# A change to a kernel

A Trainium2 kernel in raw Bass. Each change is traced through the code before it is run; then its result is given, and at the end why.

## The inputs

The reference program's inputs, by name, type and shape:

~~~text
x: float32 [16, 512, 128]
adj: float32 [512, 512]
L0_gnn_Wg0: float32 [128, 128]
L0_gnn_bg0: float32 [128]
L0_gnn_Wg1: float32 [128, 128]
L0_gnn_bg1: float32 [128]
L0_gnn_Wih: float32 [4, 512, 128]
L0_gnn_Whh: float32 [4, 512, 128]
L0_gnn_bih: float32 [4, 512]
L0_gnn_bhh: float32 [4, 512]
L1_gnn_alpha_train: float32 [512]
L1_gnn_w: float32 [128, 128]
L1_gnn_d: float32 [128]
L1_gnn_fc_in_w: float32 [128, 128]
L1_gnn_fc_in_b: float32 [128]
L2_gnn_W1: float32 [128, 128]
L2_gnn_b1: float32 [128]
L2_gnn_W2: float32 [128, 128]
L2_gnn_b2: float32 [128]
L3_gnn_W_lin: float32 [128, 128]
L3_gnn_W_val: float32 [128, 128]
L3_gnn_a: float32 [4, 32]
L3_gnn_W_out: float32 [128, 128]
L3_gnn_src: int32 [256]
L3_gnn_dst: int32 [256]
~~~

## The kernel

This version passes the check below. Parts that the changes do not touch are left out, as marked.

~~~python
from contextlib import ExitStack
import concourse.bass as bass
import numpy as np
from concourse import mybir
F32 = mybir.dt.float32
I32 = mybir.dt.int32
ALU = mybir.AluOpType
ACT = mybir.ActivationFunctionType
AX = mybir.AxisListType
ds = bass.ds
P = 128
N = 512
C = N // P
B = 16
D = 128
TINY = 1e-30
HOUSE = N - 2
class Link:
    def __init__(self, eng, sem, lag=0):
        self.eng, self.sem, self.lag, self.n = eng, sem, lag, 0
    def __call__(self, ins):
        self.n += 1
        ins.then_inc(self.sem, 1)
        if self.n > self.lag:
            self.eng.wait_ge(self.sem, self.n - self.lag)
    def flush(self):
        self.eng.wait_ge(self.sem, self.n)
    def now(self, ins):
        self.n += 1
        ins.then_inc(self.sem, 1)
        self.flush()
    def restart(self):
        self.eng.sem_clear(self.sem)
        self.n = 0
def magnitude(dve, out, x):
    return dve.scalar_tensor_tensor(out=out, in0=x, scalar=-1.0, in1=x, op0=ALU.mult, op1=ALU.max)
def take(eng, sem, n=1):
    eng.wait_ge(sem, n)
    eng.sem_inc(sem, -n)
def allocators(nc, ctx):
    def sb(name, shape, dt=F32):
        return ctx.enter_context(nc.sbuf_tensor(name, shape, dt))
    def ps(name, shape, dt=F32):
        return ctx.enter_context(nc.psum_tensor(name, shape, dt))
    def sem(name):
        return ctx.enter_context(nc.semaphore(name))
    return sb, ps, sem
def laplacian(nc, k, adj):
    with ExitStack() as ctx:
        sb, ps, sem = allocators(nc, ctx)
        sums = sb("sums", [P, 8, C])
# ... lines 52 to 59 left out
        root_ready = sem("root_ready")
        diag_ready = sem("diag_ready")
        row_ready = sem("row_ready")
        dve_link = sem("lap_dve_link")
# ... lines 64 to 66 left out
        def _(sp):
            sp.dma_start(k.adj[:], adj.rearrange("(c p) m -> p c m", p=P)).then_inc(adj_loaded, 16)
        @block.gpsimd
        def _(pool):
            link = Link(pool, pool_link)
            link(pool.memset(k.ones[:], 1.0))
            pool.affine_select(out=k.ident[:], in_=k.ones[:], compare_op=ALU.is_equal, fill=0.0, base=0,
                               pattern=[[-1, P]], channel_multiplier=1).then_inc(consts, 1)
            pool.iota(k.iota[:], pattern=[[1, N]], base=0, channel_multiplier=0,
                      allow_small_or_imprecise_dtypes=True).then_inc(consts, 1)
            pool.iota(k.node[:], pattern=[[P, C]], base=0, channel_multiplier=1,
                      allow_small_or_imprecise_dtypes=True).then_inc(consts, 1)
        @block.tensor
        def _(pe):
# ... lines 81 to 90 left out
            for c in range(C):
                last = pe.matmul(dinv_row[:, c * P:(c + 1) * P], k.ones[:], dsel[:, c, :], start=True, stop=True)
            last.then_inc(row_ready, 1)
        @block.scalar
        def _(act):
            act.wait_ge(deg_ready, 1)
            act.activation(sums[:, 5, :], sums[:, 4, :], ACT.Sqrt).then_inc(root_ready, 1)
        @block.vector
        def _(dve):
# ... lines 100 to 117 left out
            dve.tensor_scalar(deg, deg, 1.0, None, ALU.add).then_inc(deg_ready, 1)
            dve.wait_ge(root_ready, 1)
            link(dve.reciprocal(inv, root))
            link(dve.tensor_tensor(inv, inv, deg, ALU.mult))
# ... lines 122 to 125 left out
            for c in range(C):
                dve.tensor_scalar(dsel[:, c, :], k.ident[:], inv[:, c:c + 1], None, ALU.mult).then_inc(diag_ready, 1)
            link(dve.tensor_tensor(k.neg[:], k.adj[:], k.adj_t[:], ALU.add))
            link(dve.tensor_scalar(tmp, good, -1.0, 1.0, ALU.mult, ALU.add))
            link(dve.tensor_scalar(inv, inv, 0.5, None, ALU.mult))
            dve.wait_ge(row_ready, 1)
            for c in range(C):
                link(dve.scalar_tensor_tensor(out=k.neg[:, c, :], in0=k.neg[:, c, :], scalar=inv[:, c:c + 1],
# ... lines 134 to 138 left out
NB = 32
def tridiagonal(nc, k):
    with ExitStack() as ctx:
        sb, ps, sem = allocators(nc, ctx)
        A = sb("A", [P, C, N])
        below = sb("below", [P, C, N])
        first = sb("first", [P, C, N])
        x = sb("x", [P, C, 2])
        v = sb("v", [P, C])
        vw = sb("vw", [P, C, 2 * NB])
        wv = sb("wv", [P, C, 2 * NB])
        prod = sb("prod_vw", [P, C, 2 * NB])
        corr = sb("corr", [P, C])
        prod2 = sb("prod2_vw", [P, C, 2 * NB])
        corr2 = sb("corr2", [P, C])
        p = sb("p", [P, C])
        tp = sb("tp", [P, C])
        root = sb("root", [P, 1])
        tiny = sb("tiny", [P, 1])
        sc = sb("sc", [P, 8])
        pick = sb("pick", [P, 1])
        vw_t = sb("vw_t", [2 * NB, N])
        wv_t = sb("wv_t", [2 * NB, N])
        change = ps("change", [P, C, N])
        row_sums = ps("row_sums", [P, N])
        coef = ps("coef", [P, 2 * NB])
        product = ps("product", [P, C])
        row_k, sums, dot = row_sums[:, 0:2 * NB], row_sums[:, 128:130], row_sums[:, 256:257]
        set_up = sem("set_up")
        panel_clear = sem("panel_clear")
        pick_ready = sem("pick_ready")
        first_ready = sem("first_ready")
        row_ready = sem("row_ready2")
        x_ready = sem("x_ready")
        sums_ready = sem("sums_ready")
        root_ready = sem("root_ready2")
        v_ready = sem("v_ready")
        coef_ready = sem("coef_ready")
        product_ready = sem("product_ready")
        tau_ready = sem("tau_ready")
        p_ready = sem("p_ready")
        corrected = sem("corrected")
        dot_ready = sem("dot_ready")
        v_spread = sem("v_spread")
        w_ready = sem("w_ready")
        turned_ready = sem("turned_ready")
        sides_ready = sem("sides_ready")
        change_ready = sem("change_ready")
        dve_link = sem("tri_dve_link")
        act_link = sem("tri_act_link")
        pool_link = sem("tri_pool_link")
        block = ctx.enter_context(nc.Block())
        sgn, q, nb, half, tau, tau2, hk = (sc[:, i:i + 1] for i in range(7))
        def panels(eng, panel):
            for c0 in range(C):
                whole = P // NB - (c0 == C - 1)
                with eng.Fori(0, whole) as i:
                    panel(c0, i * NB + c0 * P, NB)
            panel(C - 1, N - NB, HOUSE - (N - NB))
        def flat(ap):
            return ap.rearrange("p c o -> p (c o)")
        @block.gpsimd
        def _(pool):
            link = Link(pool, pool_link)
            link(pool.memset(below[:], 1.0))
            link(pool.affine_select(out=first[:], in_=below[:], compare_op=ALU.is_equal, fill=0.0, base=-1,
                                    pattern=[[P, C], [-1, N]], channel_multiplier=1))
            pool.affine_select(out=below[:], in_=below[:], compare_op=ALU.is_gt, fill=0.0, base=0,
                               pattern=[[P, C], [-1, N]], channel_multiplier=1).then_inc(set_up, 1)
            for t, value in ((k.refl, 0.0), (k.tau, 0.0), (k.off, 0.0), (tiny, TINY)):
                pool.memset(t[:], value).then_inc(set_up, 1)
        @block.tensor
        def _(pe):
            def panel(c0, base, steps):
                o = c0 * P
                take(pe, panel_clear)
                with pe.Fori(0, steps) as _:
                    take(pe, pick_ready)
                    pe.matmul(row_k, pick[:].broadcast_to([P, P]), wv[:, c0, :], start=True, stop=True)\
                        .then_inc(row_ready, 1)
                    take(pe, first_ready)
                    take(pe, x_ready)
                    for c in range(c0, C):
                        last = pe.matmul(sums, x[:, c, 0:1].broadcast_to([P, P]), x[:, c, :], start=(c == c0),
                                         stop=(c == C - 1))
                    last.then_inc(sums_ready, 1)
                    take(pe, v_ready)
                    for c in range(c0, C):
                        last = pe.matmul(coef[:], v[:, c:c + 1].broadcast_to([P, P]), wv[:, c, :], start=(c == c0),
                                         stop=(c == C - 1))
                    last.then_inc(coef_ready, 1)
                    for r in range(c0, C):
                        for c in range(c0, C):
                            last = pe.matmul(product[:, r:r + 1], A[:, c, r * P:(r + 1) * P], v[:, c:c + 1],
                                             start=(c == c0), stop=(c == C - 1))
                    last.then_inc(product_ready, 1)
                    take(pe, p_ready)
                    for c in range(c0, C):
                        last = pe.matmul(dot, v[:, c:c + 1].broadcast_to([P, P]), p[:, c:c + 1], start=(c == c0),
                                         stop=(c == C - 1))
                    last.then_inc(dot_ready, 1)
                    take(pe, w_ready)
                for i, t in enumerate((vw, wv)):
                    for c in range(c0, C):
                        last = pe.transpose(change[0:2 * NB, i, c * P:(c + 1) * P], t[:, c, :], k.ident[:])
                last.then_inc(turned_ready, 2)
                take(pe, sides_ready, 2)
                for r in range(c0, C):
                    last = pe.matmul(change[:, r, o:N], vw_t[:, r * P:(r + 1) * P], wv_t[:, o:N], start=True, stop=True)
                last.then_inc(change_ready, 1)
            panels(pe, panel)
            pe.wait_ge(set_up, 6)
            for c in range(C):
                pe.matmul(change[:, 0, c * P:(c + 1) * P], k.ones[:], first[:, c, 0:P], start=True, stop=True)
            pe.matmul(change[:, 1, 0:P], k.ones[:], first[:, 0, P:2 * P], start=True, stop=True).then_inc(set_up, 1)
        @block.scalar
        def _(act):
            link = Link(act, act_link)
            act.wait_ge(set_up, 5)
            def panel(c0, base, steps):
                with act.Fori(0, steps) as j:
                    row = base + j
                    act.copy(pick[:], k.ident[:, ds(row - c0 * P, 1)]).then_inc(pick_ready, 1)
                    act.copy(x[:, c0:C, 1:2], first[:, c0:C, ds(row, 1)]).then_inc(first_ready, 1)
                    take(act, sums_ready)
                    act.activation(root[:], sums[:, 0:1], ACT.Sqrt, bias=tiny[:]).then_inc(root_ready, 1)
                    take(act, tau_ready)
                    link(act.activation(k.off[:, ds(row, 1)], nb, ACT.Copy, scale=-1.0))
                    link(act.copy(k.tau[:, ds(row, 1)], tau))
                    link(act.copy(k.refl[:, c0:C, ds(row, 1)], v[:, c0:C].unsqueeze(2)))
                    take(act, corrected)
                    link(act.copy(wv[:, c0:C, ds(j + NB, 1)], v[:, c0:C].unsqueeze(2)))
                    act.copy(vw[:, c0:C, ds(j, 1)], v[:, c0:C].unsqueeze(2)).then_inc(v_spread, 1)
                    link.restart()
                take(act, turned_ready)
                act.copy(wv_t[:, c0 * P:N], change[0:2 * NB, 1, c0 * P:N]).then_inc(sides_ready, 1)
            panels(act, panel)
        @block.vector
        def _(dve):
            link = Link(dve, dve_link)
            dve.wait_ge(set_up, 5)
            link(dve.tensor_scalar(A[:], k.neg[:], -1.0, None, ALU.mult))
            link(dve.memset(v[:], 0.0))
            link(dve.memset(vw[:], 0.0))
            link(dve.memset(wv[:], 0.0))
            link.restart()
            def panel(c0, base, steps):
                n = C - c0
                o = c0 * P
                xs, vs, live = x[:, c0:C, 0], v[:, c0:C], vw[:, c0:C, :]
                dve.nop().then_inc(panel_clear, 1)
                with dve.Fori(0, steps) as j:
                    row = base + j
                    take(dve, row_ready)
                    link(dve.tensor_tensor(prod[:, c0:C, :], live, row_k.unsqueeze(1).broadcast_to([P, n, 2 * NB]), ALU.mult))
                    link(dve.tensor_reduce(corr[:, c0:C], prod[:, c0:C, :], AX.X, ALU.add))
                    link(dve.tensor_tensor(xs, flat(A[:, c0:C, ds(row, 1)]), corr[:, c0:C], ALU.subtract))
                    dve.tensor_tensor(xs, xs, flat(below[:, c0:C, ds(row, 1)]), ALU.mult).then_inc(x_ready, 1)
                    square, alpha = sums[:, 0:1], sums[:, 1:2]
                    take(dve, root_ready)
                    dve.tensor_scalar(sgn, alpha, 0.0, 0.5, ALU.is_ge, ALU.subtract).then_inc(dve_link, 1)
                    dve.reciprocal(q, root[:]).then_inc(dve_link, 1)
                    link.n += 2
                    dve.wait_ge(dve_link, link.n)
                    link(dve.tensor_scalar(q, q, square, root[:], ALU.mult, ALU.add))
                    link(dve.tensor_tensor(nb, q, sgn, ALU.mult))
                    dve.scalar_tensor_tensor(out=vs, in0=flat(first[:, c0:C, ds(row, 1)]), scalar=nb, in1=xs,
                                             op0=ALU.mult, op1=ALU.add).then_inc(v_ready, 1)
                    link(dve.tensor_scalar(half, alpha, nb, square, ALU.mult, ALU.add))
                    link(dve.tensor_scalar(half, half, TINY, None, ALU.max))
                    link(dve.reciprocal(tau, half))
                    dve.scalar_tensor_tensor(out=tau2, in0=tau, scalar=-0.5, in1=tau, op0=ALU.mult,
                                             op1=ALU.mult).then_inc(tau_ready, 1)
                    take(dve, coef_ready)
                    link(dve.tensor_tensor(prod2[:, c0:C, :], live, coef[:].unsqueeze(1).broadcast_to([P, n, 2 * NB]), ALU.mult))
                    link(dve.tensor_reduce(corr2[:, c0:C], prod2[:, c0:C, :], AX.X, ALU.add))
                    take(dve, product_ready)
                    dve.tensor_tensor(p[:, c0:C], product[:, c0:C], corr2[:, c0:C], ALU.subtract).then_inc(dve_link, 1)
                    link.n += 1
                    dve.wait_ge(dve_link, link.n)
                    dve.nop().then_inc(p_ready, 1)
                    dve.nop().then_inc(corrected, 1)
                    link(dve.scalar_tensor_tensor(out=tp[:, c0:C], in0=p[:, c0:C], scalar=tau,
                                                  in1=flat(below[:, c0:C, ds(row, 1)]), op0=ALU.mult, op1=ALU.mult))
                    take(dve, v_spread)
                    take(dve, dot_ready)
                    link(dve.tensor_tensor(hk, dot, tau2, ALU.mult))
                    for t, col in ((wv, j), (vw, j + NB)):
                        last = dve.scalar_tensor_tensor(out=flat(t[:, c0:C, ds(col, 1)]), in0=vs, scalar=hk,
                                                        in1=tp[:, c0:C], op0=ALU.mult, op1=ALU.add)
                        last.then_inc(dve_link, 1)
                        link.n += 1
                    dve.wait_ge(dve_link, link.n)
                    dve.nop().then_inc(w_ready, 1)
                    link.restart()
                take(dve, turned_ready)
                dve.tensor_copy(vw_t[:, o:N], change[0:2 * NB, 0, o:N]).then_inc(sides_ready, 1)
                take(dve, change_ready)
                link(dve.tensor_tensor(A[:, c0:C, o:N], A[:, c0:C, o:N], change[:, c0:C, o:N], ALU.subtract))
                link(dve.memset(vw[:], 0.0))
                link(dve.memset(wv[:], 0.0))
                link.restart()
            panels(dve, panel)
            for c in range(C):
                link(dve.tensor_tensor(first[:, c, 0:P], A[:, c, c * P:(c + 1) * P], k.ident[:], ALU.mult))
            link(dve.tensor_scalar(first[:, 0, P:2 * P], k.ident[:], A[:, C - 1, N - 2:N - 1], None, ALU.mult))
            dve.nop().then_inc(set_up, 1)
            dve.wait_ge(set_up, 7)
            link(dve.tensor_copy(k.diag[:], change[:, 0, :]))
            link(dve.tensor_copy(k.off[:, N - 2:N - 1], change[:, 1, P - 1:P]))
ROUNDS = 7
CUTS = 15
BLOCK = 8
SPLITS = (N // 32, N // 16, N // 8, N // 4, N // 2)
def eigenvalues(nc, k):
    L = C * CUTS
    H = N // 2
    BF16 = mybir.dt.bfloat16
    EXPONENT, TOP = 0x7F800000, 0x7F000000
    with ExitStack() as ctx:
        sb, ps, sem = allocators(nc, ctx)
# ... lines 360 to 370 left out
        prod = sb("prod", [P, 2, 2, BLOCK, L])
# ... lines 372 to 389 left out
        dve_link = sem("eig_dve_link")
        block = ctx.enter_context(nc.Block())
        flat = cut[:].rearrange("p g j -> p (g j)")
        @block.gpsimd
        def _(pool):
            pool.nop().then_inc(poly_free, 2)
            with pool.Fori(0, ROUNDS * H // BLOCK // 2) as _:
                for b in range(2):
                    take(pool, poly_full)
                    take(pool, prod_free)
                    pool.tensor_tensor(prod[:, b], poly[:, b, :, 1:BLOCK + 1, :], poly[:, b, :, 2:BLOCK + 2, :],
                                       ALU.mult).then_inc(prod_full, 1)
                    pool.drain().then_inc(poly_free, 1)
        @block.scalar
        def _(act):
            act.nop().then_inc(prod_free, 2)
            with act.Fori(0, ROUNDS * H // BLOCK // 2) as _:
                for b in range(2):
                    take(act, prod_full)
                    take(act, sign_free)
                    act.activation(sign[:, b], prod[:, b], ACT.Sign).then_inc(sign_full, 1)
                    act.drain().then_inc(prod_free, 1)
        @block.tensor
        def _(pe):
            pe.nop().then_inc(sign_free, 2)
            pe.wait_ge(set_up, 2)
            with pe.Fori(0, ROUNDS) as _:
# ... lines 417 to 427 left out
        def _(dve):
            link = Link(dve, dve_link)
            dve.memset(zero[:], 0.0).then_inc(set_up, 1)
            dve.tensor_copy(identb[:], k.ident[:]).then_inc(set_up, 1)
            link(dve.tensor_copy(rows[:, 0, :], k.diag[:, 0:H]))
            link(dve.tensor_copy(rows[:, 1, :], k.diag[:, H:N][:, ::-1]))
# ... lines 434 to 447 left out
            link(dve.tensor_scalar(need[:], k.node[:], -2.0, float(N), ALU.mult, ALU.add))
            dve.nop().then_inc(total_clear, 1)
            take(dve, poly_free)
            link.restart()
            pair = Link(dve, dve_link, lag=1)
            with dve.Fori(0, ROUNDS) as _:
# ... lines 454 to 460 left out
                with dve.Fori(0, H // BLOCK // 2) as i:
                    for b in range(2):
# ... lines 463 to 471 left out
                        pair.flush()
                        dve.nop().then_inc(poly_full, 1)
                        newest = poly[:, b, :, BLOCK:BLOCK + 2, :]
                        pair.now(dve.tensor_scalar(size2[:], newest.bitcast(I32), EXPONENT, None, ALU.bitwise_and))
# ... lines 476 to 495 left out
                link(dve.tensor_reduce(count[:], total[:].rearrange("p (s l) -> p l s", l=L), AX.X, ALU.add))
                dve.nop().then_inc(total_clear, 1)
                link(dve.tensor_tensor(count[:], count[:], m[0], ALU.add))
                link(dve.tensor_tensor(fewer[:], count[:].rearrange("p (g j) -> p g j", g=C),
# ... lines 500 to 506 left out
def vectors(nc, k):
    with ExitStack() as ctx:
        sb, _, sem = allocators(nc, ctx)
# ... lines 510 to 518 left out
        root = sb("vroot", [P, C])
        s = sb("s", [P, 24, C])
        one = sb("one", [P, 16])
        root_ready = sem("vroot_ready")
# ... lines 523 to 525 left out
        dve_link = sem("vec_dve_link")
        block = ctx.enter_context(nc.Block())
        @block.gpsimd
        def _(pool):
            pool.wait_ge(top_ready, 1)
            pool.partition_all_reduce(one[:, 1:2], one[:, 0:1], P, bass.bass_isa.ReduceOp.max).then_inc(tops_ready, 1)
        @block.scalar
        def _(act):
            act.wait_ge(norm_ready, 1)
            act.activation(root[:], norm[:], ACT.Sqrt).then_inc(root_ready, 1)
        @block.vector
        def _(dve):
# ... lines 538 to 589 left out
            link(dve.tensor_tensor(gam[:], k.vec[:], k.vec[:], ALU.mult))
            dve.tensor_reduce(norm[:], gam[:], AX.X, ALU.add).then_inc(norm_ready, 1)
            dve.tensor_copy(one[:, 0:1], k.lam[:, C - 1:C]).then_inc(top_ready, 1)
            dve.wait_ge(root_ready, 1)
            link(dve.reciprocal(norm[:], root[:]))
            dve.wait_ge(tops_ready, 1)
# ... lines 596 to 598 left out
            def join(m, c):
                link(dve.tensor_scalar(se, k.off[:, m - 1:m], 0.0, 2.0, ALU.is_ge, ALU.mult))
                link(dve.tensor_scalar(se, se, -1.0, None, ALU.add))
                link(dve.tensor_tensor(ae, se, k.off[:, m - 1:m], ALU.mult))
                link(dve.tensor_tensor(a, k.vec[:, :, m - 1], norm[:], ALU.mult))
                link(dve.tensor_tensor(b, k.vec[:, :, m], norm[:], ALU.mult))
                link(dve.tensor_scalar(b, b, se, None, ALU.mult))
                link(dve.tensor_tensor(c, a, b, ALU.add))
                link(dve.tensor_tensor(d, a, b, ALU.subtract))
            def signs(out, x, factor=1.0):
                link(dve.tensor_scalar(out, x, 0.0, 2.0 * factor, ALU.is_ge, ALU.mult))
                link(dve.tensor_scalar(out, out, -factor, None, ALU.add))
# ... lines 611 to 644 left out
def back_transform(nc, k):
    LEVELS = 7
    with ExitStack() as ctx:
        sb, ps, sem = allocators(nc, ctx)
# ... lines 649 to 660 left out
        dve_link = sem("bt_dve_link")
        block = ctx.enter_context(nc.Block())
        @block.gpsimd
        def _(pool):
            pool.affine_select(out=upper[:], in_=k.ones[:], compare_op=ALU.is_gt, fill=0.0, base=0,
                               pattern=[[1, P]], channel_multiplier=-1).then_inc(consts, 1)
# ... lines 667 to 669 left out
            def mine(last):
                turn[0] += 1
                last.then_inc(pe_done, 1)
                pe.wait_ge(dve_done, turn[0])
# ... lines 674 to 712 left out
        def _(dve):
            turn = [0]
            def theirs():
                turn[0] += 1
                dve.wait_ge(pe_done, turn[0])
            def done():
                dve.drain().then_inc(dve_done, 1)
# ... lines 720 to 762 left out
            done()
def load(nc, k, ins):
    with ExitStack() as ctx:
        sb, ps, sem = allocators(nc, ctx)
# ... lines 767 to 769 left out
        square = sb("square", [P, 4, D])
# ... lines 771 to 778 left out
        def _(sp):
            for c in range(C):
                sp.dma_start(k.x[:, c], ins["x"][:, c * P:(c + 1) * P, :].rearrange("b p d -> p b d")).then_inc(k.x_loaded, 16)
            sp.wait_ge(k.x_loaded, 16 * C)
        @block.scalar
        def _(act):
            def get(to, name, view):
                act.dma_start(to, view(ins[name])).then_inc(loaded, 16)
            get(wih[:], "L0_gnn_Wih", lambda w: w.rearrange("s (g r) d -> r (s g) d", r=P))
            get(whh[:], "L0_gnn_Whh", lambda w: w.rearrange("s (g r) d -> r (s g) d", r=P))
            for i, name in enumerate(("L1_gnn_w", "L3_gnn_W_lin", "L3_gnn_W_val", "L3_gnn_W_out")):
                get(square[:, i, :], name, lambda w: w)
            for i, name in enumerate(("L0_gnn_Wg0", "L0_gnn_Wg1", "L2_gnn_W1", "L2_gnn_W2", "L1_gnn_fc_in_w")):
                get(k.w[:, i, :], name, lambda w: w)
            act.wait_ge(loaded, 16 * 11)
        @block.gpsimd
        def _(pool):
            pool.dma_start(stack[0:16, :], ins["L0_gnn_bih"].rearrange("s (g r) -> (s g) r", r=P)).then_inc(vec, 16)
            pool.dma_start(stack[16:32, :], ins["L0_gnn_bhh"].rearrange("s (g r) -> (s g) r", r=P)).then_inc(vec, 16)
            for i, name in enumerate(("L2_gnn_b1", "L1_gnn_fc_in_b", "L1_gnn_d")):
                pool.dma_start(stack[32 + i:33 + i, :], ins[name].rearrange("(o r) -> o r", o=1)).then_inc(vec, 16)
            pool.dma_start(stack[35:36, :], ins["L3_gnn_a"].rearrange("(o h) j -> o (h j)", o=1)).then_inc(vec, 16)
            for i, name in enumerate(("L0_gnn_bg0", "L0_gnn_bg1", "L2_gnn_b2")):
                pool.dma_start(k.rows[:, i, :], ins[name].rearrange("(o r) -> o r", o=1)).then_inc(vec, 16)
            pool.dma_start(k.alpha[:], ins["L1_gnn_alpha_train"].rearrange("(o n) -> o n", o=1)
                           .broadcast_to([P, N])).then_inc(vec, 16)
            for i, name in enumerate(("L3_gnn_src", "L3_gnn_dst")):
                pool.dma_start(k.edge_row[:, i, :], ins[name].rearrange("(o e) -> o e", o=1)
                               .broadcast_to([P, E])).then_inc(vec, 16)
            pool.wait_ge(vec, 16 * 12)
            pool.nop().then_inc(pool_link, 1)
        @block.tensor
        def _(pe):
# ... lines 812 to 821 left out
            for i in range(4):
                pe.transpose(area[:, 0, i * P:(i + 1) * P], square[:, i, :], k.ident[:])
            pe.transpose(area[:, 1, 0:36], stack[0:36, :], k.ident[0:36, 0:36]).then_inc(turned, 1)
        @block.vector
        def _(dve):
            for j, to in enumerate((k.wih_t, k.whh_t)):
                dve.wait_ge(turned, j + 1)
                dve.tensor_copy(to[:], area[:].rearrange("p s (g r) -> p (s g) r", r=P)).then_inc(used, 1)
            dve.wait_ge(turned, 3)
            dve.tensor_copy(k.sq_t[:], area[:, 0, :].rearrange("p (i m) -> p i m", m=P)).then_inc(used, 1)
            dve.tensor_copy(k.cols[:], area[:, 1, 0:36]).then_inc(used, 1)
            dve.wait_ge(used, 4)
            dve.tensor_tensor(k.gate_bias[:], k.cols[:, 0:16], k.cols[:, 16:32], ALU.add).then_inc(used, 1)
            dve.wait_ge(used, 5)
def graph_conv(nc, k):
    with ExitStack() as ctx:
        sb, ps, sem = allocators(nc, ctx)
# ... lines 839 to 907 left out
        def _(act):
            for i in range(B + 3):
                b = i - 1
                if 0 <= b < B:
                    act.wait_ge(ready[1], b + 1)
                    if b >= 2:
                        act.wait_ge(ready[2], b - 1)
                    act.activation(hidden[:, b % 2, :], bank[1][:, b % 2, :], ACT.Relu).then_inc(done[1], 1)
                b = i - 3
                if 0 <= b < B:
                    act.wait_ge(ready[3], b + 2)
                    act.activation(k.h[:, b, :], bank[3][:, b % 2, :], ACT.Relu).then_inc(done[3], 1)
def lstms(nc, k):
    with ExitStack() as ctx:
        sb, ps, sem = allocators(nc, ctx)
# ... lines 923 to 934 left out
        dve_link = sem("lstm_dve_link")
        block = ctx.enter_context(nc.Block())
        plan = [(s, max(1, min(s, 4) if s != 3 else 2), N // s) for s in range(1, 5)]
        FUNCS = (ACT.Sigmoid, ACT.Sigmoid, ACT.Tanh, ACT.Sigmoid)
        def windows(s, nb, nw, i, slot, t):
            return k.h[:, ds(i * (2 * nb) + slot * nb, nb), t:t + s * (nw - 1) + 1:s]
# ... lines 941 to 1018 left out
        _, ps, sem = allocators(nc, ctx)
# ... lines 1020 to 1024 left out
        def _(pe):
            for b in range(B):
                if b >= 4:
                    pe.wait_ge(used, b - 3)
                for c in range(C):
                    last = pe.transpose(bank[:, b % 4, c * P:(c + 1) * P], k.h[:, b, c * P:(c + 1) * P], k.ident[:])
                last.then_inc(ready, 1)
        @block.vector
        def _(dve):
            for b in range(B):
                dve.wait_ge(ready, b + 1)
                xb = k.x[:, :, b, :]
                dve.tensor_tensor(xb, xb, bank[:, b % 4, :].rearrange("p (c d) -> p c d", d=D), ALU.add)\
                    .then_inc(used, 1)
def layer_norm(nc, k, tag, out=None):
    R = C * B
    with ExitStack() as ctx:
        sb, _, sem = allocators(nc, ctx)
        mean = sb("mean" + tag, [P, R])
        var = sb("var" + tag, [P, R])
        root = sb("root" + tag, [P, R])
# ... lines 1046 to 1049 left out
        root_ready = sem("root_ready" + tag)
        stored = sem("stored" + tag)
        dve_link = sem("ln_dve" + tag)
        block = ctx.enter_context(nc.Block())
        @block.scalar
        def _(act):
            for c in range(C):
                act.wait_ge(centred, c + 1)
                act.activation(sq[:, c], k.x[:, c], ACT.Square).then_inc(squared, 1)
            act.wait_ge(var_ready, 1)
            act.activation(root[:], var[:], ACT.Sqrt).then_inc(root_ready, 1)
# ... lines 1061 to 1079 left out
        def _(sp):
            if out is not None:
                for c in range(C):
                    sp.wait_ge(dve_link, 3 * C + 2 + c)
                    sp.dma_start(out[:, c * P:(c + 1) * P, :].rearrange("b p d -> p b d"), k.x[:, c]).then_inc(stored, 16)
                sp.wait_ge(stored, 16 * C)
def turn_x(nc, k):
    with ExitStack() as ctx:
        _, ps, sem = allocators(nc, ctx)
# ... lines 1089 to 1094 left out
        def _(pe):
            for b in range(B):
                if b >= 4:
                    pe.wait_ge((used_dve, used_act)[b % 2], (b - 4) // 2 + 1)
                for c in range(C):
                    last = pe.transpose(bank[:, b % 4, c * P:(c + 1) * P], k.x[:, c, b, :], k.ident[:])
                last.then_inc(ready, 1)
        @block.vector
        def _(dve):
            for b in range(0, B, 2):
                dve.wait_ge(ready, b + 1)
                dve.tensor_copy(k.h[:, b, :], bank[:, b % 4, :]).then_inc(used_dve, 1)
        @block.scalar
        def _(act):
            for b in range(1, B, 2):
                act.wait_ge(ready, b + 1)
                act.copy(k.h[:, b, :], bank[:, b % 4, :]).then_inc(used_act, 1)
STEPS = 8
def diffusion(nc, k):
    dt = 1.0 / STEPS
    from math import comb
    with ExitStack() as ctx:
        sb, ps, sem = allocators(nc, ctx)
        S = sb("S", [P, C, N])
        half = sb("half", [P, N])
        keep = sb("keep", [P, N])
        scaled = sb("scaled_w", [P, D])
        W = sb("W", [P, D])
# ... lines 1123 to 1128 left out
        M = q
# ... lines 1130 to 1132 left out
        dve_link = sem("df_dve")
# ... lines 1134 to 1136 left out
        G = B // 4
# ... lines 1138 to 1175 left out
            def evacuate(buf, j, add=False):
                nt, g = j % C, j // C
                take(dve, full[0])
                view = bank[:, j % 8, :].rearrange("p (b d) -> p b d", d=D)
                to = k.x[:, nt, g * 4:g * 4 + 4, :] if add else acc[:, buf, nt, g * 4:g * 4 + 4, :]
                if add:
                    dve.tensor_tensor(to, to, view, ALU.add).then_inc(free[0], 1)
                else:
                    dve.tensor_copy(to, view).then_inc(free[0], 1)
# ... lines 1185 to 1197 left out
            def evacuate(buf, j):
                nt, g = j % C, j // C
                take(act, full[1])
                act.copy(acc[:, buf, nt, g * 4:g * 4 + 4, :], bank[:, j % 8, :].rearrange("p (b d) -> p b d", d=D))\
                    .then_inc(free[1], 1)
# ... lines 1203 to 1255 left out
        sb, ps, sem = allocators(nc, ctx)
# ... lines 1257 to 1326 left out
        def _(act):
            for b in range(B):
                act.wait_ge(ready[1], b + 1)
                if b >= 2:
                    act.wait_ge(ready[2], b - 1)
                act.activation(hid[:, b % 2, :], bank[1][:, b % 2, :], ACT.Relu, bias=k.cols[:, 32:33])\
                    .then_inc(done[1], 1)
E = 256
HEADS = 4
EC = E // P
def attention(nc, k):
    DH = D // HEADS
    with ExitStack() as ctx:
        sb, ps, sem = allocators(nc, ctx)
# ... lines 1341 to 1369 left out
        dve_link = sem("at_link")
# ... lines 1371 to 1373 left out
        def _(pool):
            pool.memset(a_cols[:], 0.0).then_inc(pool_done, 1)
# ... lines 1376 to 1378 left out
            def theirs():
                turn[0] += 1
                pe.wait_ge(dve_done, turn[0])
            def mine(last):
                last.then_inc(pe_done, 1)
# ... lines 1384 to 1466 left out
        def _(act):
            act.wait_ge(to_act, 1)
            act.activation(log_row[:], tmp[:, 0, :], ACT.Ln).then_inc(act_done, 1)
            act.wait_ge(to_act, 2)
            act.activation(score[:], top[:], ACT.Exp).then_inc(act_done, 1)
# ... lines 1472 to 1475 left out
            def theirs():
                turn[0] += 1
                dve.wait_ge(pe_done, turn[0])
            def mine():
                dve.drain().then_inc(dve_done, 1)
# ... lines 1481 to 1575 left out
        sb, _, sem = allocators(nc, ctx)
        k = Kept()
        k.ones = sb("ones", [P, P])
        k.ident = sb("ident", [P, P])
# ... lines 1580 to 1589 left out
            k.refl = sb("refl", [P, C, N])
            k.tau = sb("tau", [P, N])
# ... lines 1592 to 1600 left out
        sb, _, sem = allocators(nc, ctx)
# ... lines 1602 to 1608 left out
        k.alpha = sb("alpha", [P, N])
# ... lines 1610 to 1627 left out
def kernel(**inputs):
# ... lines 1629 to 1633 left out
    arrays, ins = {}, {}
    for name in inputs:
        a = _np.ascontiguousarray(inputs[name])
        arrays[name + "_dram"] = a
        ins[name] = nc.dram_tensor(name + "_dram", a.shape, _mybir.dt.from_np(a.dtype), kind="ExternalInput").ap()
    out = nc.dram_tensor("out_dram", (16, 512, 128), _mybir.dt.float32, kind="ExternalOutput").ap()
# ... lines 1640 to 1643 left out
~~~

## The check

Each version is built for the chip and then run in the instruction-level simulator with its race detector on. The run must end, and the outputs must be finite and agree with the reference within bounds. A version can fail by a data race, a semaphore race, a deadlock, NaN or inf, wrong values, a read of memory that it has not written, or a refusal by the build. The simulator fills memory that was never written with NaN and refuses most reads of bytes that still belong to an earlier tile. The race detector takes semaphore waits and drains, with what follows from them, as order. Queue order serves between TensorE's matmuls and transposes, except in the row-tile case below; on another engine it does not order a compute instruction's write after an earlier compute instruction's read, whatever the distance. It also counts as data races, when nothing orders them, two engines on one PSUM bank and 32-partition quadrant, reads included; two matmuls from different row tiles of one tiling mode into one bank and quadrant; and two Pool instructions in which different Q7 cores both read or both write the same 16 partitions, the cores being counted from each operand's start partition. A wait on an engine's compute instruction covers its earlier compute instructions. Most reads of SBUF or PSUM bytes last written under another tensor's name are refused, padding included.

## Change 1, to the kernel above

~~~diff
--- before.py
+++ after.py
@@ -23,6 +23,9 @@
         ins.then_inc(self.sem, 1)
         if self.n > self.lag:
             self.eng.wait_ge(self.sem, self.n - self.lag)
+    def start(self, ins):
+        self.n += 1
+        ins.then_inc(self.sem, 1)
     def flush(self):
         self.eng.wait_ge(self.sem, self.n)
     def now(self, ins):
@@ -140,47 +143,59 @@
 def tridiagonal(nc, k):
     with ExitStack() as ctx:
         sb, ps, sem = allocators(nc, ctx)
+        BF16 = mybir.dt.bfloat16
+        PARTS = 3
         A = sb("A", [P, C, N])
+        parts = sb("A_parts", [P, PARTS, C, N], BF16)
+        rest = sb("rest", [P, C, N])
         below = sb("below", [P, C, N])
         first = sb("first", [P, C, N])
-        x = sb("x", [P, C, 2])
-        v = sb("v", [P, C])
+        xev = sb("xev", [P, 3, C])
+        x_rest = sb("x_rest", [P, C])
+        x_parts = sb("x_parts", [P, C, PARTS], BF16)
+        xx = sb("xx", [P, 2, C])
+        xx_sum = sb("xx_sum", [P, 2])
+        pp = sb("pp", [P, 2, C])
+        pp_sum = sb("pp_sum", [P, 2])
         vw = sb("vw", [P, C, 2 * NB])
         wv = sb("wv", [P, C, 2 * NB])
         prod = sb("prod_vw", [P, C, 2 * NB])
         corr = sb("corr", [P, C])
         prod2 = sb("prod2_vw", [P, C, 2 * NB])
         corr2 = sb("corr2", [P, C])
+        ae = sb("ae", [P, C])
+        ax = sb("ax", [P, C])
+        side = sb("side", [P, C])
         p = sb("p", [P, C])
         tp = sb("tp", [P, C])
+        w = sb("w_col", [P, C])
+        t1 = sb("t1", [P, C])
         root = sb("root", [P, 1])
         tiny = sb("tiny", [P, 1])
-        sc = sb("sc", [P, 8])
-        pick = sb("pick", [P, 1])
+        sc = sb("sc", [P, 12])
         vw_t = sb("vw_t", [2 * NB, N])
         wv_t = sb("wv_t", [2 * NB, N])
         change = ps("change", [P, C, N])
-        row_sums = ps("row_sums", [P, N])
+        row_e = ps("row_e", [P, 2 * NB])
         coef = ps("coef", [P, 2 * NB])
-        product = ps("product", [P, C])
-        row_k, sums, dot = row_sums[:, 0:2 * NB], row_sums[:, 128:130], row_sums[:, 256:257]
+        product = ps("product", [P, C, PARTS])
+        totals = ps("totals", [P, 4])
+        square, alpha, pe_, pv_ = (totals[:, i:i + 1] for i in range(4))
         set_up = sem("set_up")
         panel_clear = sem("panel_clear")
-        pick_ready = sem("pick_ready")
-        first_ready = sem("first_ready")
+        grown = sem("grown")
         row_ready = sem("row_ready2")
         x_ready = sem("x_ready")
+        coef_ready = sem("coef_ready")
+        xx_ready = sem("xx_ready")
         sums_ready = sem("sums_ready")
         root_ready = sem("root_ready2")
-        v_ready = sem("v_ready")
-        coef_ready = sem("coef_ready")
+        parts_ready = sem("parts_ready")
         product_ready = sem("product_ready")
         tau_ready = sem("tau_ready")
-        p_ready = sem("p_ready")
-        corrected = sem("corrected")
+        pp_ready = sem("pp_ready")
         dot_ready = sem("dot_ready")
         v_spread = sem("v_spread")
-        w_ready = sem("w_ready")
         turned_ready = sem("turned_ready")
         sides_ready = sem("sides_ready")
         change_ready = sem("change_ready")
@@ -188,7 +203,7 @@
         act_link = sem("tri_act_link")
         pool_link = sem("tri_pool_link")
         block = ctx.enter_context(nc.Block())
-        sgn, q, nb, half, tau, tau2, hk = (sc[:, i:i + 1] for i in range(7))
+        sgn, q, nb, half, tau, tau2, hk, nv1, nw1, m = (sc[:, i:i + 1] for i in range(10))
         def panels(eng, panel):
             for c0 in range(C):
                 whole = P // NB - (c0 == C - 1)
@@ -213,31 +228,29 @@
                 o = c0 * P
                 take(pe, panel_clear)
                 with pe.Fori(0, steps) as _:
-                    take(pe, pick_ready)
-                    pe.matmul(row_k, pick[:].broadcast_to([P, P]), wv[:, c0, :], start=True, stop=True)\
-                        .then_inc(row_ready, 1)
-                    take(pe, first_ready)
+                    take(pe, grown)
+                    near = range(c0, min(c0 + 2, C))
+                    for c in near:
+                        last = pe.matmul(row_e[:], xev[:, 1, c:c + 1].broadcast_to([P, P]), wv[:, c, :],
+                                         start=(c == c0), stop=(c == near[-1]))
+                    last.then_inc(row_ready, 1)
                     take(pe, x_ready)
                     for c in range(c0, C):
-                        last = pe.matmul(sums, x[:, c, 0:1].broadcast_to([P, P]), x[:, c, :], start=(c == c0),
-                                         stop=(c == C - 1))
-                    last.then_inc(sums_ready, 1)
-                    take(pe, v_ready)
-                    for c in range(c0, C):
-                        last = pe.matmul(coef[:], v[:, c:c + 1].broadcast_to([P, P]), wv[:, c, :], start=(c == c0),
-                                         stop=(c == C - 1))
+                        last = pe.matmul(coef[:], xev[:, 0, c:c + 1].broadcast_to([P, P]), wv[:, c, :],
+                                         start=(c == c0), stop=(c == C - 1))
                     last.then_inc(coef_ready, 1)
+                    take(pe, xx_ready)
+                    pe.matmul(totals[:, 0:2], k.ones[:], xx_sum[:], start=True, stop=True).then_inc(sums_ready, 1)
+                    take(pe, parts_ready)
                     for r in range(c0, C):
                         for c in range(c0, C):
-                            last = pe.matmul(product[:, r:r + 1], A[:, c, r * P:(r + 1) * P], v[:, c:c + 1],
-                                             start=(c == c0), stop=(c == C - 1))
+                            for i in range(PARTS):
+                                last = pe.matmul(product[:, r, :], parts[:, i, c, r * P:(r + 1) * P], x_parts[:, c, :],
+                                                 start=(c == c0 and i == 0), stop=(c == C - 1 and i == PARTS - 1))
                     last.then_inc(product_ready, 1)
-                    take(pe, p_ready)
-                    for c in range(c0, C):
-                        last = pe.matmul(dot, v[:, c:c + 1].broadcast_to([P, P]), p[:, c:c + 1], start=(c == c0),
-                                         stop=(c == C - 1))
-                    last.then_inc(dot_ready, 1)
-                    take(pe, w_ready)
+                    take(pe, pp_ready)
+                    pe.matmul(totals[:, 2:4], k.ones[:], pp_sum[:], start=True, stop=True).then_inc(dot_ready, 1)
+                take(pe, grown)
                 for i, t in enumerate((vw, wv)):
                     for c in range(c0, C):
                         last = pe.transpose(change[0:2 * NB, i, c * P:(c + 1) * P], t[:, c, :], k.ident[:])
@@ -256,19 +269,18 @@
             link = Link(act, act_link)
             act.wait_ge(set_up, 5)
             def panel(c0, base, steps):
+                v = xev[:, 2, c0:C]
                 with act.Fori(0, steps) as j:
                     row = base + j
-                    act.copy(pick[:], k.ident[:, ds(row - c0 * P, 1)]).then_inc(pick_ready, 1)
-                    act.copy(x[:, c0:C, 1:2], first[:, c0:C, ds(row, 1)]).then_inc(first_ready, 1)
                     take(act, sums_ready)
-                    act.activation(root[:], sums[:, 0:1], ACT.Sqrt, bias=tiny[:]).then_inc(root_ready, 1)
+                    act.activation(root[:], square, ACT.Sqrt, bias=tiny[:]).then_inc(root_ready, 1)
                     take(act, tau_ready)
+                    link(act.copy(wv[:, c0:C, ds(j + NB, 1)], v.unsqueeze(2)))
+                    link(act.copy(vw[:, c0:C, ds(j, 1)], v.unsqueeze(2)))
                     link(act.activation(k.off[:, ds(row, 1)], nb, ACT.Copy, scale=-1.0))
                     link(act.copy(k.tau[:, ds(row, 1)], tau))
-                    link(act.copy(k.refl[:, c0:C, ds(row, 1)], v[:, c0:C].unsqueeze(2)))
-                    take(act, corrected)
-                    link(act.copy(wv[:, c0:C, ds(j + NB, 1)], v[:, c0:C].unsqueeze(2)))
-                    act.copy(vw[:, c0:C, ds(j, 1)], v[:, c0:C].unsqueeze(2)).then_inc(v_spread, 1)
+                    link(act.copy(k.refl[:, c0:C, ds(row, 1)], v.unsqueeze(2)))
+                    act.nop().then_inc(v_spread, 1)
                     link.restart()
                 take(act, turned_ready)
                 act.copy(wv_t[:, c0 * P:N], change[0:2 * NB, 1, c0 * P:N]).then_inc(sides_ready, 1)
@@ -278,65 +290,95 @@
             link = Link(dve, dve_link)
             dve.wait_ge(set_up, 5)
             link(dve.tensor_scalar(A[:], k.neg[:], -1.0, None, ALU.mult))
-            link(dve.memset(v[:], 0.0))
-            link(dve.memset(vw[:], 0.0))
-            link(dve.memset(wv[:], 0.0))
+            link(dve.memset(xev[:], 0.0))
             link.restart()
             def panel(c0, base, steps):
                 n = C - c0
                 o = c0 * P
-                xs, vs, live = x[:, c0:C, 0], v[:, c0:C], vw[:, c0:C, :]
+                x, e, v = (xev[:, i, c0:C] for i in range(3))
+                live = vw[:, c0:C, :]
+                a, a_rest = A[:, c0:C, o:N], rest[:, c0:C, o:N]
+                a_parts = [parts[:, i, c0:C, o:N] for i in range(PARTS)]
+                def wide(ap):
+                    return ap.unsqueeze(1).broadcast_to([P, n, 2 * NB])
+                link.start(dve.memset(vw[:], 0.0))
+                link.start(dve.memset(wv[:], 0.0))
+                link.start(dve.tensor_copy(e, flat(first[:, c0:C, ds(base, 1)])))
+                link.start(dve.tensor_tensor(x, flat(A[:, c0:C, ds(base, 1)]), flat(below[:, c0:C, ds(base, 1)]), ALU.mult))
+                link(dve.tensor_copy(a_parts[0], a))
+                dve.nop().then_inc(grown, 1)
+                dve.nop().then_inc(x_ready, 1)
+                link(dve.tensor_tensor(a_rest, a, a_parts[0], ALU.subtract))
+                link(dve.tensor_copy(a_parts[1], a_rest))
+                link(dve.tensor_tensor(a_parts[2], a_rest, a_parts[1], ALU.subtract))
                 dve.nop().then_inc(panel_clear, 1)
+                link.restart()
                 with dve.Fori(0, steps) as j:
                     row = base + j
+                    link.start(dve.tensor_tensor(xx[:, :, c0:C], xev[:, 0:2, c0:C],
+                                                 xev[:, 0:1, c0:C].broadcast_to([P, 2, n]), ALU.mult))
+                    link(dve.tensor_copy(x_parts[:, c0:C, 0], x))
+                    link.start(dve.tensor_reduce(xx_sum[:], xx[:, :, c0:C], AX.X, ALU.add))
+                    link(dve.tensor_tensor(x_rest[:, c0:C], x, x_parts[:, c0:C, 0], ALU.subtract))
+                    dve.nop().then_inc(xx_ready, 1)
+                    link(dve.tensor_copy(x_parts[:, c0:C, 1], x_rest[:, c0:C]))
+                    link(dve.tensor_tensor(x_parts[:, c0:C, 2], x_rest[:, c0:C], x_parts[:, c0:C, 1], ALU.subtract))
+                    dve.nop().then_inc(parts_ready, 1)
                     take(dve, row_ready)
-                    link(dve.tensor_tensor(prod[:, c0:C, :], live, row_k.unsqueeze(1).broadcast_to([P, n, 2 * NB]), ALU.mult))
+                    link(dve.tensor_tensor(prod[:, c0:C, :], live, wide(row_e[:]), ALU.mult))
                     link(dve.tensor_reduce(corr[:, c0:C], prod[:, c0:C, :], AX.X, ALU.add))
-                    link(dve.tensor_tensor(xs, flat(A[:, c0:C, ds(row, 1)]), corr[:, c0:C], ALU.subtract))
-                    dve.tensor_tensor(xs, xs, flat(below[:, c0:C, ds(row, 1)]), ALU.mult).then_inc(x_ready, 1)
-                    square, alpha = sums[:, 0:1], sums[:, 1:2]
+                    link.start(dve.tensor_tensor(ae[:, c0:C], flat(A[:, c0:C, ds(row + 1, 1)]), corr[:, c0:C], ALU.subtract))
+                    take(dve, coef_ready)
+                    link(dve.tensor_tensor(prod2[:, c0:C, :], live, wide(coef[:]), ALU.mult))
+                    link(dve.tensor_reduce(corr2[:, c0:C], prod2[:, c0:C, :], AX.X, ALU.add))
                     take(dve, root_ready)
-                    dve.tensor_scalar(sgn, alpha, 0.0, 0.5, ALU.is_ge, ALU.subtract).then_inc(dve_link, 1)
-                    dve.reciprocal(q, root[:]).then_inc(dve_link, 1)
-                    link.n += 2
-                    dve.wait_ge(dve_link, link.n)
+                    link.start(dve.tensor_scalar(sgn, alpha, 0.0, 0.5, ALU.is_ge, ALU.subtract))
+                    link(dve.reciprocal(q, root[:]))
                     link(dve.tensor_scalar(q, q, square, root[:], ALU.mult, ALU.add))
                     link(dve.tensor_tensor(nb, q, sgn, ALU.mult))
-                    dve.scalar_tensor_tensor(out=vs, in0=flat(first[:, c0:C, ds(row, 1)]), scalar=nb, in1=xs,
-                                             op0=ALU.mult, op1=ALU.add).then_inc(v_ready, 1)
-                    link(dve.tensor_scalar(half, alpha, nb, square, ALU.mult, ALU.add))
-                    link(dve.tensor_scalar(half, half, TINY, None, ALU.max))
+                    link.start(dve.tensor_scalar(half, alpha, nb, square, ALU.mult, ALU.add))
+                    link.start(dve.scalar_tensor_tensor(out=v, in0=e, scalar=nb, in1=x, op0=ALU.mult, op1=ALU.add))
+                    link(dve.scalar_tensor_tensor(out=side[:, c0:C], in0=ae[:, c0:C], scalar=nb, in1=corr2[:, c0:C],
+                                                  op0=ALU.mult, op1=ALU.subtract))
+                    link.start(dve.tensor_scalar(half, half, TINY, None, ALU.max))
+                    link(dve.tensor_scalar(nv1, alpha, nb, -1.0, ALU.add, ALU.mult))
                     link(dve.reciprocal(tau, half))
-                    dve.scalar_tensor_tensor(out=tau2, in0=tau, scalar=-0.5, in1=tau, op0=ALU.mult,
-                                             op1=ALU.mult).then_inc(tau_ready, 1)
-                    take(dve, coef_ready)
-                    link(dve.tensor_tensor(prod2[:, c0:C, :], live, coef[:].unsqueeze(1).broadcast_to([P, n, 2 * NB]), ALU.mult))
-                    link(dve.tensor_reduce(corr2[:, c0:C], prod2[:, c0:C, :], AX.X, ALU.add))
+                    link(dve.scalar_tensor_tensor(out=tau2, in0=tau, scalar=-0.5, in1=tau, op0=ALU.mult, op1=ALU.mult))
+                    dve.nop().then_inc(tau_ready, 1)
                     take(dve, product_ready)
-                    dve.tensor_tensor(p[:, c0:C], product[:, c0:C], corr2[:, c0:C], ALU.subtract).then_inc(dve_link, 1)
-                    link.n += 1
-                    dve.wait_ge(dve_link, link.n)
-                    dve.nop().then_inc(p_ready, 1)
-                    dve.nop().then_inc(corrected, 1)
+                    link(dve.tensor_reduce(ax[:, c0:C], product[:, c0:C, :], AX.X, ALU.add))
+                    link(dve.tensor_tensor(p[:, c0:C], ax[:, c0:C], side[:, c0:C], ALU.add))
+                    link(dve.tensor_tensor(pp[:, :, c0:C], xev[:, 1:3, c0:C],
+                                           p[:, c0:C].unsqueeze(1).broadcast_to([P, 2, n]), ALU.mult))
+                    link.start(dve.tensor_reduce(pp_sum[:], pp[:, :, c0:C], AX.X, ALU.add))
+                    link(dve.tensor_copy(e, flat(first[:, c0:C, ds(row + 1, 1)])))
+                    dve.nop().then_inc(pp_ready, 1)
                     link(dve.scalar_tensor_tensor(out=tp[:, c0:C], in0=p[:, c0:C], scalar=tau,
                                                   in1=flat(below[:, c0:C, ds(row, 1)]), op0=ALU.mult, op1=ALU.mult))
                     take(dve, v_spread)
                     take(dve, dot_ready)
-                    link(dve.tensor_tensor(hk, dot, tau2, ALU.mult))
+                    link.start(dve.tensor_tensor(m, pe_, tau, ALU.mult))
+                    link(dve.tensor_tensor(hk, pv_, tau2, ALU.mult))
+                    link.start(dve.scalar_tensor_tensor(out=nw1, in0=nv1, scalar=hk, in1=m, op0=ALU.mult, op1=ALU.subtract))
+                    link.start(dve.scalar_tensor_tensor(out=w[:, c0:C], in0=v, scalar=hk, in1=tp[:, c0:C],
+                                                        op0=ALU.mult, op1=ALU.add))
                     for t, col in ((wv, j), (vw, j + NB)):
-                        last = dve.scalar_tensor_tensor(out=flat(t[:, c0:C, ds(col, 1)]), in0=vs, scalar=hk,
-                                                        in1=tp[:, c0:C], op0=ALU.mult, op1=ALU.add)
-                        last.then_inc(dve_link, 1)
-                        link.n += 1
-                    dve.wait_ge(dve_link, link.n)
-                    dve.nop().then_inc(w_ready, 1)
+                        link.start(dve.scalar_tensor_tensor(out=flat(t[:, c0:C, ds(col, 1)]), in0=v, scalar=hk,
+                                                            in1=tp[:, c0:C], op0=ALU.mult, op1=ALU.add))
+                    link.flush()
+                    dve.nop().then_inc(grown, 1)
+                    link(dve.scalar_tensor_tensor(out=t1[:, c0:C], in0=v, scalar=nw1, in1=ae[:, c0:C],
+                                                  op0=ALU.mult, op1=ALU.add))
+                    link(dve.scalar_tensor_tensor(out=t1[:, c0:C], in0=w[:, c0:C], scalar=nv1, in1=t1[:, c0:C],
+                                                  op0=ALU.mult, op1=ALU.add))
+                    link(dve.tensor_tensor(x, t1[:, c0:C], flat(below[:, c0:C, ds(row + 1, 1)]), ALU.mult))
+                    dve.nop().then_inc(x_ready, 1)
                     link.restart()
+                take(dve, x_ready)
                 take(dve, turned_ready)
                 dve.tensor_copy(vw_t[:, o:N], change[0:2 * NB, 0, o:N]).then_inc(sides_ready, 1)
                 take(dve, change_ready)
-                link(dve.tensor_tensor(A[:, c0:C, o:N], A[:, c0:C, o:N], change[:, c0:C, o:N], ALU.subtract))
-                link(dve.memset(vw[:], 0.0))
-                link(dve.memset(wv[:], 0.0))
+                link(dve.tensor_tensor(a, a, change[:, c0:C, o:N], ALU.subtract))
                 link.restart()
             panels(dve, panel)
             for c in range(C):
~~~

### Trace

1. The diff, hunk by hunk.
 - `Link.start`: counts and increments, with no wait.
 - Allocations: adds `parts` (bf16, 3×4×512), `rest`, `xev` (x, e, v), `x_parts`, `xx`, `pp` and small columns. `row_e` and `totals` replace `row_sums`; `product` becomes [P, C, 3].
 - Semaphores: six go; `grown`, `xx_ready`, `parts_ready`, `pp_ready` arrive.
 - PE: e-row over `near`, coef from x, totals through `k.ones`, 9-way bf16 product, an extra `take(pe, grown)` after the loop.
 - ACT: `pick`/`x` copies and `corrected` go; `v_spread` moves to a nop at the end.
 - DVE: panel set-up, step body and tail are rewritten.

2. PSUM. `change` is 4×2 KiB, four banks; `row_e`, `coef`, `product`, `totals` make four more. Did small tensors already get separate banks? The old DVE read `coef` after `coef_ready` while PE wrote `product`; sharing a bank would have collided, and that version passes. Eight banks are 16 KiB, the exact capacity. Printed outer allocations use `sb, _, sem`, so no outer PSUM tensor is seen. It fits.

3. SBUF grows by 12288 B for `parts`, 8192 B for `rest` and under 1 KiB otherwise. Lines of `build` and `spectral` are partly left out, so the total cannot be formed.

4. `grown`. Per panel DVE increments once in set-up and once per step: 33 for 32 steps, 31 for the last panel of 30. PE takes one per step plus one after the loop: 33 and 31. Can two be outstanding? PE's decrement precedes the e-row matmul, whose `row_ready` DVE takes before the step's next increment. The after-loop take precedes `turned_ready`, which DVE takes before the next panel's set-up. No.

5. `x_ready`. DVE gives 33, PE takes 32, and `take(dve, x_ready)` eats the last. At trip 0 PE's decrement precedes `coef_ready`, which DVE takes long before its new nop. After trip 31 the only unit left is DVE's own. The next panel starts from 0.

6. Other handshakes in one trip. DVE posts `xx_ready` and `parts_ready` before taking `row_ready`; PE posts `row_ready`, `coef_ready`, `sums_ready`, then product. ACT posts `root_ready` after `sums_ready`. DVE posts `tau_ready`, takes `product_ready`, posts `pp_ready`, takes `v_spread` and `dot_ready`. No cycle. Each semaphore's next increment lies behind a semaphore posted after the previous decrement, for example `parts_ready` behind `product_ready`.

7. `link` counting. `start` skips waits, yet each following `link` or `flush` waits for the full count, including the started instructions. `link.restart()` stands after set-up, at the end of the traced loop body and at the panel end, each after a full wait. So `sem_clear` meets no pending increment and each trip starts at 0.

8. DVE hazards between unwaited neighbours. The Trainium skill's Vector engine page warns that DRAIN does not make a same-engine read-after-write safe.
 - `xx` then `x_parts` part 0: both only read x/e; the waiting `link` precedes the `xx_sum` reduce.
 - `half`, `v`, `side`: inputs `nb`, `ae`, `corr2` were waited; `side` waits all three before `half` is rewritten.
 - The `pp_sum` reduce beside the copy to `e`: `pp` was waited, so its read of old e has finished.
 - `nw1` reads `m` and `hk`, both waited by the `hk` link. `w` and the two column writes do not feed one another; `flush` closes them before `t1`.
 No pair stays open.

9. Cross-engine hazards.
 - `e` is rewritten before `pp_ready`; PE's only reader, the e-row, ended at `row_ready`.
 - x is rewritten at the trip's end; PE's coef read ended at `coef_ready`.
 - ACT writes `wv` column j+32 and `vw` column j after `tau_ready`. Without `corrected`, could PE or DVE still read them? PE's two `wv` reads ended before `row_ready`/`coef_ready`, and DVE's `prod`/`prod2` reads were linked before `tau_ready`. Closed.
 - ACT reads v, `nb`, `tau`; DVE meanwhile writes e, p, pp, tp, other bytes. `hk` and later v follow `v_spread`, which now follows all five linked ACT copies.
 - `x_parts` and `parts` are rewritten after `product_ready`; `xx_sum` after the `root_ready` chain; `pp_sum` after `dot_ready`.
 - The panel-start memsets of `vw`/`wv` follow `turned_ready`, hence PE's transposes.

10. Bank collisions. While PE writes `product`, DVE reads `row_e`, `coef`, `totals`: other banks. `totals`: ACT's read of `square` completes before `root_ready`, then DVE reads. PE's write of columns 2:4 follows `pp_ready`, after `half` and `nv1` were waited. The next write to 0:2 follows `xx_ready`, after `hk`'s read. PE rewriting `row_e` follows `grown`, after `prod` was waited. None overlaps.

11. Accumulation. Does `start` for column group r=1 of `product` harm r=0? The Trainium skill's PSUM page says first_mm clears bits, not data, over the bank; groups are sequential, so finished columns stay. The same holds for `totals`: alpha is not needed after 2:4 is written.

12. First writes. `xev` is memset. Each panel writes `parts` over c0:C and o:N, exactly the blocks PE reads. `vw`/`wv` are memset whole in every set-up. All three columns of `x_parts` precede `parts_ready`. `totals` and `product` are written before reads. `k.ones` is already read as a matmul operand in `laplacian`.

13. Bounds. The last row is 480+29=509; `row + 1` is 510, inside N. At row 127, e sits at 128, in chunk 1, so `near`=(0,1) covers it; for c0=3 `near` is (3), and e reaches at most 511.

14. Algebra. v = x+nb·e, so p = A_x + nb·A_e − corrections; `side` = nb·(Ae−corr) − corr2 matches. v1 = alpha+nb, `nv1` its negative. w1 = tau·pe + hk·v1, and `nw1` = nv1·hk − m = −w1. Hence `t1` = ae − v·w1 − w·v1, the updated column row+1, masked by `below` at row+1. `pp` rows are e·p then v·p, matching `pe_`, `pv_`. At a panel start x is rebuilt from the updated A, so drift does not cross panels.

15. Precision. Three bf16 parts carry about 24 bits; all nine products accumulate in fp32 PSUM, and the reduce over 3 columns is fp32. No large loss.

16. Operand legality. Product operands are both bf16, output fp32. DVE's bf16 writes go to SBUF only. Each DVE op has at most one PSUM tensor input (`m`, `hk`, `wide(...)`); pointer scalars do not count. `nv1` mixes a pointer scalar with an immediate; the Trainium skill gives the immediate as fp32 whatever the other scalar's dtype. For c0=3 the reduce sees [P,2,1], keeping its last axis by the slice form. All operands start at partition 0, so no quadrant hang.

17. Weighing. No printed line yields a fault. The riskiest new access is ACT's early write to `vw`/`wv` without `corrected`, closed by `link(dve.tensor_reduce(corr2[:, c0:C], ...))` standing before `tau_ready`. Residual doubt lies in the unseen SBUF total and exact PSUM fill. The forecast is a pass.

Verdict before the run: it passes the check (chance of passing: 82 in 100).

### Result

The version passed the check.

## Why change 1 passed

A near version deadlocked:

~~~text
DeadlockException: Deadlock detected!
simulate(): machine quiescent with 5 timeline(s) still parked — deadlock:
  Core 0: DVE waits for an instruction of its own.
  The program has branches, so an instruction said to be still to come may never run.
  Core 0: DVE is stuck at I-835 (EventSemaphore, just before kernel.py:310): tri_dve_link (Sem128) is 6 and must be >= 7. DVE I-819 (Memset, kernel.py:303) adds 1 on each pass of its loop, and DVE is stuck in that loop at I-835; 236 more instructions would add to it.
[cut]
~~~

From that version to this one:

~~~diff
--- before.py
+++ after.py
@@ -292,4 +292,5 @@
             link(dve.tensor_scalar(A[:], k.neg[:], -1.0, None, ALU.mult))
             link(dve.memset(xev[:], 0.0))
+            link.restart()
             def panel(c0, base, steps):
                 n = C - c0
@@ -379,4 +380,5 @@
                 take(dve, change_ready)
                 link(dve.tensor_tensor(a, a, change[:, c0:C, o:N], ALU.subtract))
+                link.restart()
             panels(dve, panel)
             for c in range(C):
~~~

The easiest place to break was the count that set-up waits on. `Link.n` is a Python number fixed when `panel` is traced, while the semaphore runs on through every pass of `with eng.Fori(0, whole) as i`. Set-up makes five increments (four `link.start` calls, two of them memsets, then `link(dve.tensor_copy(a_parts[0], a))`) before its first wait. That wait counts right on every pass only if the semaphore enters each pass at the value that `n` had when the panel was traced; in this version both are 0.

Two `link.restart()` lines secure this: the one after `link(dve.memset(xev[:], 0.0))` and the one after `link(dve.tensor_tensor(a, a, change[:, c0:C, o:N], ALU.subtract))`.

The near version lacks both. Its trace enters with `n` = 2, so the first wait is for 7. Pass one reaches 2 + 5 = 7. The restarts inside set-up and the step loop then clear the semaphore, the subtract adds 1, and pass two reaches only 1 + 5 = 6. The message says 6 where 7 is needed, with a Memset adding 1 on each pass. The stuck wait is likely the one after the `a_parts[0]` copy. By the code, the first restart alone would leave pass two one ahead (6 against 5); the second alone would leave it at 5 against 7. Neither was run. The rule comes from the code, and the message confirms it.

On a chip. No chip run of this version is shown, and a pass in the simulator leaves that open.

The trace in hindsight. The forecast was right. Step 7 decided it: it counts the started instructions into the next wait and names the `link.restart()` at the panel end. It does not name the restart after the `xev` memset, which the second pass of the first traced panel needs (without it, 5 against 7); this is a gap. Step 17 put the main risk at ACT's early `vw`/`wv` writes, whereas the near version broke on the link count. The recounts hold: 33 and 31 for `grown`, 12288 B and 8192 B, row 510 as the last `row + 1`. Steps 3 and 17 left the SBUF total and the full PSUM open, and the result settles both as accepted by the build. Step 2's separate banks rest on an inference from the earlier passing version.

To carry over. When a change puts counted instructions into code traced once but run in a loop, check that the Python count and the semaphore agree at loop entry and at the back edge. Work out the second pass's first wait with numbers.
